# A change to a kernel

A Trainium2 kernel in raw Bass. Each change is traced through the code before it is run; then its result is given, and at the end why.

## The inputs

From the reference program:

~~~python
kernel_name = 'mk_seq_preln_d2_jaxref_r8_9b059a'
~~~

The reference program's inputs, by name, type and shape:

~~~text
L0_attn_x: bfloat16 [1, 2048, 256]
L0_attn_W_qkv: bfloat16 [256, 768]
L0_attn_b_qkv: bfloat16 [768]
L0_attn_W_out: bfloat16 [256, 256]
L0_attn_b_out: bfloat16 [256]
L0_ffn_router_w: float32 [2048, 256]
L0_ffn_router_b: float32 [2048]
L0_ffn_expert_w: float32 [8, 256, 256]
L0_ffn_expert_b: float32 [8, 256]
L1_attn_d_kv_w: float32 [64, 256]
L1_attn_d_kv_b: float32 [64]
L1_attn_u_k_w: float32 [2048, 64]
L1_attn_u_k_b: float32 [2048]
L1_attn_u_v_w: float32 [2048, 64]
L1_attn_u_v_b: float32 [2048]
L1_attn_d_q_w: float32 [64, 256]
L1_attn_d_q_b: float32 [64]
L1_attn_u_q_w: float32 [2048, 64]
L1_attn_u_q_b: float32 [2048]
L1_attn_qr_w: float32 [1024, 64]
L1_attn_qr_b: float32 [1024]
L1_attn_out_w: float32 [256, 2048]
L1_attn_out_b: float32 [256]
L1_ffn_SU_ug: float32 [256]
L1_ffn_SU_dp: float32 [1024]
L1_ffn_Wscale_ug: float32 [2048]
L1_ffn_Wscale_dp: float32 [256]
L1_ffn_W_up: float32 [1024, 256]
L1_ffn_W_gate: float32 [1024, 256]
L1_ffn_W_down: float32 [256, 1024]
~~~

## The kernel

This version passes the check below. Parts that the changes do not touch are left out, as marked.

~~~python
from contextlib import ExitStack
import concourse.bass as bass
from concourse import mybir
F32 = mybir.dt.float32
BF16 = mybir.dt.bfloat16
F32R = mybir.dt.float32r
ACT = mybir.ActivationFunctionType
ALU = mybir.AluOpType
AX_X = mybir.AxisListType.X
P = 128
BANK = 512
EPS = 1e-5
MASKED = -1e30
class Signal:
    def __init__(self, sem):
        self.sem, self.n, self.trip, self.per = sem, 0, None, 0
    def by(self, ins, step=1):
        ins.then_inc(self.sem, step)
        self.n += step
        return self.n
    def lift(self, eng):
        eng.sem_inc(self.sem, 1)
        self.n += 1
    def wait(self, eng, n=None):
        n = self.n if n is None else n
        eng.wait_ge(self.sem, n if self.trip is None else self.trip * self.per + n)
    def enter(self, trip, per):
        self.trip, self.per, self.start = trip, per, self.n
    def leave(self, trips):
        assert self.n - self.start == self.per, (self.n - self.start, self.per)
        self.n, self.trip = self.start + trips * self.per, None
def decoder_two_layers(nc, x_in, wqk, bqk, wv, bv, wout, bout, rwT, rb, ewT, eb,
# ... lines 33 to 35 left out
    T, D = x_in.shape[1], x_in.shape[2]
    NT, KD, NB = T // P, D // P, T // BANK
    NH = wqk.shape[1]
    HD = 16
    E, O = 8, D
    C = 64
    DH = 128
    INTER = wupT.shape[1]
    NI = INTER // P
    pe, dve, act, pool, sp = nc.tensor, nc.vector, nc.scalar, nc.gpsimd, nc.sync
    top = ExitStack()
    def sb(ctx, name, shape, dt=F32):
        return ctx.enter_context(nc.sbuf_tensor(name, shape, dt))
    def signal(name):
        return Signal(top.enter_context(nc.semaphore(name)))
    with top:
        psS = top.enter_context(nc.psum_tensor("psS", [P, 4 * BANK], F32))
        psT = [top.enter_context(nc.psum_tensor(f"psT{i}", [P, BANK], F32)) for i in range(2)]
        psO = top.enter_context(nc.psum_tensor("psO", [P, BANK], F32))
        psP = top.enter_context(nc.psum_tensor("psP", [P, BANK], F32))
        psTb = [t[:, :].bitcast(BF16) for t in psT]
        s_load0, s_load1, s_load2, s_load3 = (signal(f"s_load{i}") for i in range(4))
# ... lines 58 to 68 left out
        s_nm = signal("s_nm")
        s_exp = signal("s_exp")
        s_tr = signal("s_tr")
        s_te = signal("s_te")
        s_tea = signal("s_tea")
        s_pv = signal("s_pv")
# ... lines 75 to 88 left out
        def link(ins):
            s_dve.by(ins)
            s_dve.wait(dve)
        def load(sig, dst, src, eng=None):
            sig.by((eng or sp).dma_start(dst, src), 16)
        def broadcast(src):
            return src.partition_broadcast(P)
        ident = sb(top, "ident", [P, P])
# ... lines 97 to 139 left out
        def attend(tiles, per, idn, score, P2, PT, value, width, store):
            dt = F32 if per == 4 else BF16
            scored, normed = {}, {}
            def front(n):
# ... lines 144 to 146 left out
                for j in range(banks):
                    if n == 0:
                        s_exp.wait(pe)
                    elif j < -(-tiles[n - 1][1] // BANK):
                        s_exp.wait(pe, scored[n - 1][0] + j + 1)
                    s_sc.by(score(i, j, min(BANK, keys - j * BANK)))
                    w = min(BANK, keys - j * BANK)
# ... lines 154 to 156 left out
                if n >= 1:
                    s_exp.wait(dve, scored[n - 1][1])
                s_nm.by(dve.tensor_reduce(nmax[:, b:b + 1], pmax[:, 0:banks], AX_X, ALU.max, negate=True))
                return banks
            def exps(n, banks):
                b = n % 2
                i, keys = tiles[n]
                start = s_exp.n
                s_nm.wait(act)
                if n >= 2:
                    s_tr.wait(act, normed[n - 2][0])
                    s_on.wait(act, normed[n - 2][1])
                else:
                    s_tr.wait(act, self_tr[0])
                for j in range(banks):
                    w = min(BANK, keys - j * BANK)
# ... lines 173 to 175 left out
            def back(n, middle):
# ... lines 177 to 181 left out
                for q, (g0, cnt) in enumerate(groups):
                    s_exp.wait(pe, scored[n][1] if q == 0 else scored[n][0] + 1)
                    bank_free[q % 2][0].wait(pe, bank_free[q % 2][1])
                    bank = psT[q % 2][:, :] if per == 4 else psTb[q % 2]
# ... lines 186 to 192 left out
                    eng = act if use_act else dve
                    s_tr.wait(eng)
                    s_pv.wait(eng, pv_done[0])
                    src = bank[:, 0:cnt * P]
                    if use_act:
# ... lines 198 to 206 left out
                banks = -(-keys // BANK)
                s_exp.wait(dve, scored[n][1])
                link(dve.reduce_sum(rden[:, b:b + 1], den[:, b, 0:banks], AX_X))
                link(dve.reciprocal(rden[:, b:b + 1], rden[:, b:b + 1]))
                s_pv.wait(dve)
                s_on.by(dve.tensor_scalar(store(i), psO[:, b * width:(b + 1) * width], rden[:, b:b + 1], None, ALU.mult))
                normed[n] = (s_tr.n, s_on.n)
                pv_done[0] = s_pv.n
            def sums(n, q, groups, copied):
                g0, cnt = groups[q]
                b = n % 2
                copied[q][0].wait(pe, copied[q][1])
                if q == 0:
                    s_on.wait(pe, on_before[0])
                for m in range(cnt):
                    ins = pe.matmul(psO[:, b * width:(b + 1) * width], PT[:, q, m * P:(m + 1) * P], value(g0 + m),
                                    start=(g0 + m == 0), stop=(g0 + m == groups[-1][0] + groups[-1][1] - 1))
                if q == len(groups) - 1:
                    s_pv.by(ins)
                    on_before[0] = s_on.n + 1
# ... lines 227 to 240 left out
        nmax = sb(top, "nmax", [P, 2])
        den = sb(top, "den", [P, 2, 4])
        rden = sb(top, "rden", [P, 2])
        x1 = sb(first_layer, "x1", [P, NT, D], BF16)
        with ExitStack() as L:
# ... lines 246 to 261 left out
            PT = sb(L, "PT0", [P, 2, 8 * P], BF16)
# ... lines 263 to 323 left out
                def score(i, j, w):
                    last = (j + 1) * BANK >= (i + 1) * P
                    ins = pe.matmul(psS[:, j * BANK:j * BANK + w], qT[:, i * P:(i + 1) * P],
                                    kT[:, j * BANK:j * BANK + w], start=True, stop=not last)
                    if last:
                        ins = pe.matmul(psS[:, i * P:(i + 1) * P], identb[:, :], maskb[:, :], start=False, stop=True)
                    return ins
# ... lines 331 to 357 left out
        with ExitStack() as L:
            hB = sb(L, "hB", [P, NT, D], BF16)
            hBT = sb(L, "hBT", [P, KD, T], BF16)
            EO = E * O
# ... lines 362 to 374 left out
            csum = sb(L, "csum", [P, E])
            def split3(dst, src):
                for s in range(3):
                    link(dve.tensor_copy(dst[s], src))
                    if s < 2:
                        link(dve.tensor_tensor(src, src, dst[s], ALU.subtract))
# ... lines 381 to 390 left out
            to_features(hB, hBT, identb[:, :], BF16)
            def products(bank, t, parts, q, cols):
                for s in range(3):
                    for k in range(KD):
                        pe.matmul(bank, hBT[:, k, t * P:(t + 1) * P], parts[s][:, k, cols],
                                  start=(s == 0 and k == 0), stop=False)
                for s in range(3):
                    ins = pe.matmul(bank, onesb[:, :], b3[s][:, q, cols], start=False, stop=(s == 2))
                return ins
            def logits(t):
                s_lc.wait(pe)
                for j in range(4):
                    s_lg.by(products(psS[:, j * BANK:(j + 1) * BANK], t, rw3, 0, slice(j * BANK, (j + 1) * BANK)))
            def experts(t):
                s_mix.wait(pe)
                for j, bank in enumerate((psT[0], psT[1], psO, psP)):
                    s_ex.by(products(bank[:, :], t, ew3, 1, slice(j * BANK, (j + 1) * BANK)))
            logits(0)
            for t in range(NT):
# ... lines 410 to 426 left out
                link(dve.tensor_tensor(lo4[:, 3, :], lo4[:, 0, :], tmp[:, 0, :], ALU.max))
                s_gap.by(dve.tensor_tensor(gap[:, :], hi4[:, 3, :], lo4[:, 3, :], ALU.subtract))
                s_gap.wait(act)
                act.activation(w12[:, 0, :], gap[:, :], ACT.Sigmoid)
                s_sig.by(act.activation(w12[:, 1, :], gap[:, :], ACT.Sigmoid, scale=-1.0))
                best = hi4[:, 3:4, :].broadcast_to([P, E, O])
                second = lo4[:, 3:4, :].broadcast_to([P, E, O])
                dve.tensor_tensor(sel[:, :, 0, :], Lg[:, :, :], best, ALU.is_equal)
                link(dve.tensor_tensor(sel[:, :, 1, :], Lg[:, :, :], second, ALU.is_equal))
                s_sig.wait(dve)
                dve.tensor_tensor(sel[:, :, 0, :], sel[:, :, 0, :], w12[:, 0:1, :].broadcast_to([P, E, O]), ALU.mult)
                link(dve.tensor_tensor(sel[:, :, 1, :], sel[:, :, 1, :], w12[:, 1:2, :].broadcast_to([P, E, O]), ALU.mult))
                link(dve.tensor_reduce(csum[:, :], sel[:, :, :, :].rearrange("p e s o -> p e (s o)"), AX_X, ALU.add))
                for e in range(E):
                    bank = (psT[0], psT[1], psO, psP)[e // 2]
                    s_ex.wait(dve, 4 * t + e // 2 + 1)
                    prev = x1[:, t, :] if e == 0 else x2[:, t, :]
                    ins = dve.scalar_tensor_tensor(out=x2[:, t, :], in0=bank[:, (e % 2) * O:(e % 2 + 1) * O],
                                                   scalar=csum[:, e:e + 1], in1=prev, op0=ALU.mult, op1=ALU.add)
                    if e < E - 1:
                        link(ins)
# ... lines 448 to 451 left out
        with ExitStack() as L:
            SLOTS = NH + 1
            SCALE = float(DH + C) ** -0.5
            latent, rotary = slice(C, 2 * C), slice(0, C)
            lat_hi = sb(L, "lat_hi", [P, T], F32R)
            lat_lo = sb(L, "lat_lo", [P, T], F32R)
            kv_both = sb(L, "kv_both", [P, NT, 2 * C], F32R)
            BT = sb(L, "BT", [P, SLOTS, D])
            fold_hi = sb(L, "fold_hi", [C, SLOTS, C], F32R)
            fold_lo = sb(L, "fold_lo", [C, SLOTS, C], F32R)
            beta = sb(L, "beta", [P, SLOTS])
            qr_hi = [sb(L, f"qr_hi{r}", [P, SLOTS, C], F32R) for r in range(2)]
            qr_lo = [sb(L, f"qr_lo{r}", [P, SLOTS, C], F32R) for r in range(2)]
            br = [sb(L, f"br{r}", [P, SLOTS]) for r in range(2)]
            trig = sb(L, "trig", [P, T])
            load(s_load3, trig[:, :], c_trig)
            for r, src in enumerate((br1, br2)):
                for half in (rotary, latent):
                    load(s_load3, br[r][half, 0:NH], src)
            with ExitStack() as N:
                outw_s = sb(N, "outw_s", [P, NH, D])
                uv_s = sb(N, "uv_s", [P, NH, C])
                buv_s = sb(N, "buv_s", [P, NH])
                outb_s = sb(N, "outb_s", [P, D])
                blat_s = sb(N, "blat_s", [P, 1])
# ... lines 477 to 489 left out
                layernorm(x2, hC)
                to_features(hC, hCT, ident[:, :], F32)
                for j in range(NB):
                    for k in range(KD):
                        ins = pe.matmul(psS[:, j * BANK:(j + 1) * BANK], dlat_s[:, k, :], hCT[:, k, j * BANK:(j + 1) * BANK],
                                        start=(k == 0), stop=(k == KD - 1))
                s_mm.by(ins)
                s_mm.wait(dve)
                link(dve.tensor_scalar(latf, psS[:, :], blat_s[:, 0:1], None, ALU.add))
                link(dve.tensor_copy(lat_hi[:, :], latf))
                link(dve.tensor_tensor(lat_lo[:, :], latf, lat_hi[:, :].bitcast(F32), ALU.subtract))
                s_dve.wait(pe)
                for g in range(NT // 4):
                    s_ev.wait(pe)
                    for m in range(4):
                        ins = pe.transpose(psT[0][:, m * P:(m + 1) * P], latf[:, (4 * g + m) * P:(4 * g + m + 1) * P], ident[:, :])
                    s_mm.by(ins)
                    s_mm.wait(dve)
# ... lines 508 to 530 left out
            with ExitStack() as N:
# ... lines 532 to 537 left out
                load(s_load3, bq_s[:, :], bq)
                for r, src in enumerate((qr1T, qr2T)):
                    for half in (rotary, latent):
                        load(s_load3, qr_s[r][half, :, :], src)
                s_load3.wait(pe)
                s_load3.wait(dve)
                for r in range(2):
                    dve.tensor_scalar(qr_s[r][rotary, :, :], qr_s[r][rotary, :, :], SCALE, None, ALU.mult)
                    link(dve.tensor_scalar(br[r][rotary, 0:NH], br[r][rotary, 0:NH], SCALE, None, ALU.mult))
                    link(dve.tensor_copy(qr_hi[r][:, 0:NH, :], qr_s[r][:, :, :]))
                    link(dve.tensor_tensor(qr_lo[r][:, 0:NH, :], qr_s[r][:, :, :], qr_hi[r][:, 0:NH, :].bitcast(F32), ALU.subtract))
                for g in range(2):
                    bank = psT[g]
                    for m in range(8):
                        ins = pe.matmul(bank[0:C, m * C:(m + 1) * C], uq_s[:, 8 * g + m, :], uk_s[:, 8 * g + m, :],
                                        start=True, stop=True)
                    s_mm.by(ins)
                    s_mm.wait(dve)
                    heads = slice(8 * g, 8 * g + 8)
                    src = bank[0:C, :].rearrange("p (h c) -> p h c", c=C)
                    link(dve.tensor_copy(fold_hi[:, heads, :], src))
                    link(dve.tensor_tensor(fold_lo[:, heads, :], src, fold_hi[:, heads, :].bitcast(F32), ALU.subtract))
                for h in range(NH):
                    ins = pe.matmul(psP[0:C, h:h + 1], uk_s[:, h, :], bq_s[:, h:h + 1], start=True, stop=True)
                s_mm.by(ins)
                s_mm.wait(dve)
                link(dve.memset(beta[:, :], 0.0))
                link(dve.tensor_copy(beta[latent, 0:NH], psP[0:C, 0:NH]))
                link(dve.tensor_scalar(beta[latent, 0:NH], beta[latent, 0:NH], SCALE, None, ALU.mult))
                for row in (beta, *br):
                    dve.tensor_copy(row[:, NH:SLOTS], row[:, 0:1])
                for w in (fold_hi, fold_lo, *qr_hi, *qr_lo):
                    link(dve.tensor_copy(w[:, NH:SLOTS, :], w[:, 0:1, :].bitcast(F32)))
                for b in range(2):
                    dve.tensor_copy(qk_hi[b][latent, 1, :], lat_hi[latent, :].bitcast(F32))
                    link(dve.tensor_copy(qk_lo[b][latent, 1, :], lat_lo[latent, :].bitcast(F32)))
                nc.all_engine_barrier()
            wr_hi = [sb(L, f"wr_hi{r}", [P, P], F32R) for r in range(2)]
            wr_lo = [sb(L, f"wr_lo{r}", [P, P], F32R) for r in range(2)]
            fh = sb(L, "fh", [C, 2, C], F32R)
            fl = sb(L, "fl", [C, 2, C], F32R)
            rot = [sb(L, f"rot{r}", [C, 2, BANK]) for r in range(2)]
            qlat = sb(L, "qlat", [P, BANK])
            prob = sb(L, "prob", [P, 2, T])
            probT = sb(L, "probT", [P, NT, 2 * P], F32R)
            beta_h = sb(L, "beta_h", [P, 1])
            cT = sb(L, "cT", [P, P])
            part = sb(L, "part", [P, D])
            s_wt = signal("s_wt")
            s_pj = signal("s_pj")
            s_pd = signal("s_pd")
            s_qk = signal("s_qk")
            s_m0 = signal("s_m0")
            s_hi = signal("s_hi")
            s_lo = signal("s_lo")
            s_rd = signal("s_rd")
            s_ct = signal("s_ct")
            s_op = signal("s_op")
            s_aa = signal("s_aa")
            s_ac = signal("s_ac")
            s_pa = signal("s_pa")
            for w in (*wr_hi, *wr_lo):
                link(dve.tensor_scalar(w[:, :], ident[:, :], 0.0, None, ALU.mult))
            s_dve.wait(pool)
            for sig, eng in ((s_wt, pool), (s_qk, pool), (s_pj, pe), (s_op, pe), (s_pd, dve), (s_m0, dve), (s_hi, act),
                             (s_lo, dve), (s_rd, dve), (s_ct, dve), (s_ac, pool), (s_aa, act), (s_pa, act)):
                sig.lift(eng)
            def take_weights(slot):
                s_pj.wait(pool)
                s_pa.wait(pool)
                s_qk.wait(pool)
                s_ac.wait(pool)
                flat = lambda a: a.rearrange("p a n -> p (a n)")
                for r in range(2):
                    for w, src in ((wr_hi[r], qr_hi[r]), (wr_lo[r], qr_lo[r])):
                        for rows in (rotary, latent):
                            s_wt.wait(pool)
                            s_wt.by(pool.tensor_copy(w[rows, rows], flat(src[rows, slot, :])))
                for w, src in ((fh, fold_hi), (fl, fold_lo)):
                    s_wt.wait(pool)
                    s_wt.by(pool.tensor_copy(w[:, :, :], src[:, slot, :].broadcast_to([C, 2, C])))
                s_wt.wait(pool)
                s_wt.by(pool.tensor_copy(beta_h[:, :], beta[:, slot]))
            def project(piece, slot, b):
                j, kind = divmod(piece, 3)
                cols = slice(j * BANK, (j + 1) * BANK)
                s_aa.wait(pe)
                s_pa.wait(pe)
                s_pd.wait(pe)
                s_wt.wait(pe)
                if kind < 2:
                    pe.matmul(psP[:, :], wr_lo[kind][:, :], lat_hi[:, cols], start=True, stop=False)
                    pe.matmul(psP[:, :], wr_hi[kind][:, :], lat_lo[:, cols], start=False, stop=False)
                    s_pj.by(pe.matmul(psP[:, :], wr_hi[kind][:, :], lat_hi[:, cols], start=False, stop=True))
                else:
                    pe.matmul(psP[:, :], fl[:, :, :].rearrange("p a n -> p (a n)"), lat_hi[0:C, cols], start=True, stop=False)
                    pe.matmul(psP[:, :], fh[:, :, :].rearrange("p a n -> p (a n)"), lat_lo[0:C, cols], start=False, stop=False)
                    s_pj.by(pe.matmul(psP[:, :], fh[:, :, :].rearrange("p a n -> p (a n)"), lat_hi[0:C, cols], start=False, stop=True))
            def read_piece(piece, slot, b):
                j, kind = divmod(piece, 3)
                cols = slice(j * BANK, (j + 1) * BANK)
                eng = dve if kind < 2 else act
                s_pj.wait(eng)
                s_qk.wait(eng)
                if kind < 2:
                    for m, rows in enumerate((rotary, latent)):
                        ins = dve.scalar_tensor_tensor(out=rot[kind][:, m, :], in0=psP[rows, :], scalar=br[kind][rows, slot],
                                                       in1=trig[(rotary, latent)[kind], cols], op0=ALU.add, op1=ALU.mult)
                    s_pd.by(ins)
                else:
                    s_wt.wait(act)
                    act.activation(qlat[latent, :], psP[latent, :], ACT.Identity, bias=beta_h[latent, 0:1], scale=SCALE)
                    s_sc.wait(act)
                    s_pa.by(act.activation(qk_hi[b][latent, 0, cols], psP[latent, :], ACT.Identity, bias=beta_h[latent, 0:1],
                                           scale=SCALE))
                if kind == 0:
                    return
                (s_pd if kind == 1 else s_pa).wait(pool)
                s_sc.wait(pool)
                s_qk.wait(pool)
                s_ac.wait(pool)
                s_wt.wait(pool)
                if kind == 1:
                    hi, lo, whole = qk_hi[b][rotary, :, cols], qk_lo[b][rotary, :, cols], rot[0][:, :, :]
                    s_qk.by(pool.tensor_tensor(hi, whole, rot[1][:, :, :], ALU.add))
                    s_qk.wait(pool)
                    s_qk.by(pool.tensor_tensor(whole, whole, rot[1][:, :, :], ALU.add))
                    s_qk.wait(pool)
                else:
                    hi, lo, whole = qk_hi[b][latent, 0, cols], qk_lo[b][latent, 0, cols], qlat[latent, :]
                s_qk.by(pool.tensor_tensor(lo, whole, hi.bitcast(F32), ALU.subtract))
            tok = {}
            def scores(n, j):
                b, i = (n // NT) % 2, n % NT
                q, k = slice(i * P, (i + 1) * P), slice(j * BANK, (j + 1) * BANK)
                bank = psS[:, j * BANK:(j + 1) * BANK]
                s_exp.wait(pe, tok["exp"][j // 2])
                if i == 0 and j == 0:
                    s_qk.wait(pe)
                pe.matmul(bank, qk_lo[b][:, 0, q], qk_hi[b][:, 1, k], start=True, stop=False)
                pe.matmul(bank, qk_hi[b][:, 0, q], qk_lo[b][:, 1, k], start=False, stop=False)
                s_sc.by(pe.matmul(bank, qk_hi[b][:, 0, q], qk_hi[b][:, 1, k], start=False, stop=True))
            def half_max(n, half):
                s_sc.wait(dve)
                s_m0.by(dve.tensor_reduce(pmax[:, half:half + 1], psS[:, half * 2 * BANK:(half + 1) * 2 * BANK], AX_X, ALU.max))
            def row_max(n):
                s_m0.wait(dve)
                s_exp.wait(dve)
                s_nm.by(dve.tensor_reduce(nmax[:, n % 2:n % 2 + 1], pmax[:, 0:2], AX_X, ALU.max, negate=True))
            def exponentials(n):
                p = n % 2
                s_nm.wait(act)
                s_tr.wait(act, tok["tr"])
                s_rd.wait(act, tok["rd"])
                tok["exp"] = []
                for half in range(2):
                    cols = slice(half * 2 * BANK, (half + 1) * 2 * BANK)
                    tok["exp"].append(s_exp.by(act.activation(prob[:, p, cols], psS[:, cols], ACT.Exp, bias=nmax[:, p:p + 1],
                                                              scale=1.0, accum_out=den[:, p, half:half + 1])))
            def turn(n, g):
                p = n % 2
                bank = psT[g % 2][:, :]
                s_exp.wait(pe, tok["exp_now"][g // 2])
                s_lo.wait(pe, tok["lo"][g % 2])
                for m in range(4):
                    ins = pe.transpose(bank[:, m * P:(m + 1) * P], prob[:, p, (4 * g + m) * P:(4 * g + m + 1) * P], ident[:, :])
                s_tr.by(ins)
                src = bank.rearrange("p (m q) -> p m q", q=P)
                hi = probT[:, 4 * g:4 * g + 4, 0:P]
                s_tr.wait(act)
                s_pv.wait(act, tok["pv"][g])
                s_hi.by(act.copy(hi, src))
                return s_hi.n
            def low(g, hi_at):
                s_hi.wait(dve, hi_at)
                src = psT[g % 2][:, :].rearrange("p (m q) -> p m q", q=P)
                tok["lo"][g % 2] = s_lo.by(dve.tensor_tensor(probT[:, 4 * g:4 * g + 4, P:2 * P], src,
                                                             probT[:, 4 * g:4 * g + 4, 0:P].bitcast(F32), ALU.subtract))
            def context(n, g, lo_at):
                s_lo.wait(pe, lo_at)
                if g == 0:
                    s_ct.wait(pe)
                for m in range(4 * g, 4 * g + 4):
                    ins = pe.matmul(psO[:, 0:2 * P], kv_both[:, m, :], probT[:, m, :], start=(m == 0), stop=(m == NT - 1))
                tok["pv"][g] = s_pv.by(ins)
            def output(n, slot):
                i, p = n % NT, n % 2
                s_ct.wait(pe)
                s_pd.wait(pe)
                s_pa.wait(pe)
                s_op.by(pe.matmul(psP[:, 0:D], cT[:, :], BT[:, slot, :].rearrange("p a n -> p (a n)"), start=True, stop=True))
                s_op.wait(act)
                s_rd.wait(act)
                s_ac.wait(act)
                s_aa.by(act.activation(part[:, :], psP[:, 0:D], ACT.Copy, scale=rden[:, p:p + 1]))
                s_aa.wait(pool)
                s_qk.wait(pool)
                s_wt.wait(pool)
                s_ac.wait(pool)
                s_ac.by(pool.tensor_tensor(x2[:, i, :], x2[:, i, :], part[:, :], ALU.add))
            def step(n, this, before, nxt):
                i = n % NT
                piece = i - 1 if 1 <= i <= 12 else None
                tok["exp_now"] = tok["exp"]
                scores(n + 1, 0)
                scores(n + 1, 1)
                half_max(n + 1, 0)
                h0 = turn(n, 0)
                low(0, h0)
                l0 = s_lo.n
                output(n - 1, before if i == 0 else this)
                scores(n + 1, 2)
                h1 = turn(n, 1)
                scores(n + 1, 3)
                low(1, h1)
                l1 = s_lo.n
                half_max(n + 1, 1)
                row_max(n + 1)
                if piece is not None:
                    project(piece, nxt, (n // NT + 1) % 2)
                h2 = turn(n, 2)
                context(n, 0, l0)
                low(2, h2)
                l2 = s_lo.n
                h3 = turn(n, 3)
                tr_now = s_tr.n
                exponentials(n + 1)
                tok["tr"] = tr_now
                low(3, h3)
                l3 = s_lo.n
                if piece is not None:
                    read_piece(piece, nxt, (n // NT + 1) % 2)
                context(n, 1, l1)
                context(n, 2, l2)
                context(n, 3, l3)
                p = n % 2
                s_exp.wait(dve, tok["exp_now"][1])
                link(dve.reduce_sum(den[:, p, 2:3], den[:, p, 0:2], AX_X))
                tok["rd"] = s_rd.by(dve.reciprocal(rden[:, p:p + 1], den[:, p, 2:3]))
                s_pv.wait(dve)
                s_op.wait(dve)
                s_ct.by(dve.tensor_reduce(cT[:, :], psO[:, 0:2 * P].rearrange("p (s q) -> p q s", s=2), AX_X, ALU.add))
                if i == 0:
                    take_weights(nxt)
            first = slice(0, 1)
            take_weights(first)
            for piece in range(12):
                project(piece, first, 0)
                read_piece(piece, first, 0)
            tok.update(exp=[s_exp.n] * 2, tr=s_tr.n, rd=s_rd.n, lo=[s_lo.n] * 2, pv=[s_pv.n] * 4)
            for j in range(NB):
                scores(0, j)
                if j % 2:
                    half_max(0, j // 2)
            row_max(0)
            exponentials(0)
            tok["tr"] = s_tr.n
            s_rd.by(dve.memset(rden[:, :], 0.0))
            s_ct.by(dve.tensor_scalar(cT[:, :], ident[:, :], 0.0, None, ALU.mult))
            tok["rd"] = s_rd.n
            signals = (s_sc, s_exp, s_nm, s_pv, s_dve, s_tr, s_wt, s_pj, s_pd, s_pa, s_qk, s_m0, s_hi, s_lo, s_rd, s_ct,
                       s_op, s_aa, s_ac)
            PER_TILE = {s_sc: NB, s_exp: 2, s_nm: 1, s_pv: 4, s_dve: 1, s_tr: 4, s_m0: 2, s_hi: 4, s_lo: 4, s_rd: 1, s_ct: 1,
                        s_op: 1, s_aa: 1, s_ac: 1}
            PER_HEAD = {s_wt: 11, s_pj: 3 * NB, s_pd: 2 * NB, s_pa: NB, s_qk: 4 * NB}
            with nc.Fori(0, NH // 2) as pair:
                for sig in signals:
                    sig.enter(pair, 2 * NT * PER_TILE[sig] if sig in PER_TILE else 2 * PER_HEAD[sig])
                for n in range(2 * NT):
                    slot = [bass.ds(pair * 2 + n // NT + more, 1) for more in range(2)]
                    step(n, before=slot[0], this=slot[1], nxt=slot[1])
                for sig in signals:
                    sig.leave(NH // 2)
            output(2 * NT - 1, slice(NH, NH + 1))
            s_ac.wait(dve)
            nc.all_engine_barrier()
        with ExitStack() as L:
            hD = sb(L, "hD", [P, NT, D])
            hDT = sb(L, "hDT", [P, KD, T])
            had = sb(L, "had", [P, 2, P])
            wug = sb(L, "wug", [P, 2, KD, INTER])
            wdn = sb(L, "wdn", [P, NI, D])
            wugH = sb(L, "wugH", [P, 2, KD, INTER])
# ... lines 821 to 829 left out
            load(s_load4, had[:, :, :], c_had.rearrange("s p n -> p s n"))
            for u, w in enumerate((wupT, wgateT)):
                load(s_load4, wug[:, u, :, :], w.rearrange("(k p) n -> p k n", p=P))
            load(s_load4, wdn[:, :, :], wdownT.rearrange("(k p) n -> p k n", p=P))
# ... lines 834 to 839 left out
            s_load4.wait(act)
            link(dve.tensor_scalar(wsd[:, :], wsd[:, :], float(INTER) ** -0.5, None, ALU.mult))
            def minus(a, b):
                return bin(a & b).count("1") % 2
            for u in range(2):
                for k in range(KD):
                    for c in range(INTER // BANK):
                        s_ev.wait(pe)
                        cols = slice(c * BANK, (c + 1) * BANK)
                        for g in range(KD):
                            ins = pe.matmul(psO[:, :], had[:, minus(k, g), :], wug[:, u, g, cols], start=(g == 0), stop=(g == KD - 1))
                        s_mm.by(ins)
                        s_mm.wait(dve)
# ... lines 853 to 898 left out
def kernel(**inputs):
# ... lines 900 to 903 left out
    T, D = a["L0_attn_x"].shape[1:]
    NH, HD, C, DH, E = 16, 16, 64, 128, 8
    lay = {}
    lay["x"] = a["L0_attn_x"]
    W, b = a["L0_attn_W_qkv"], a["L0_attn_b_qkv"]
    wq, wk = W[:, 0:D].reshape(D, NH, HD), W[:, D:2 * D].reshape(D, NH, HD)
    lay["wqk"] = np.concatenate([wq, wq, wk], axis=2)
    bq, bk = b[0:D].reshape(NH, HD), b[D:2 * D].reshape(NH, HD)
    lay["bqk"] = np.concatenate([bq, bq, bk], axis=1).T
    lay["wv"], lay["bv"] = W[:, 2 * D:], b[2 * D:]
    lay["wout"], lay["bout"] = a["L0_attn_W_out"], a["L0_attn_b_out"]
    lay["rwT"] = a["L0_ffn_router_w"].reshape(D, E, D).transpose(2, 1, 0).reshape(D, E * D)
    lay["rb"] = a["L0_ffn_router_b"].reshape(D, E).T.reshape(1, E * D)
    lay["ewT"] = a["L0_ffn_expert_w"].transpose(2, 0, 1).reshape(D, E * D)
    lay["eb"] = a["L0_ffn_expert_b"].reshape(1, E * D)
    lay["dlatT"] = np.concatenate([a["L1_attn_d_q_w"], a["L1_attn_d_kv_w"]], axis=0).T
    lay["blat"] = np.concatenate([a["L1_attn_d_q_b"], a["L1_attn_d_kv_b"]]).reshape(2 * C, 1)
    lay["uq"], lay["uk"] = a["L1_attn_u_q_w"], a["L1_attn_u_k_w"]
    lay["bq"] = a["L1_attn_u_q_b"].reshape(NH, DH).T
    lay["uv"], lay["buv"] = a["L1_attn_u_v_w"], a["L1_attn_u_v_b"].reshape(NH, DH).T
    qr = a["L1_attn_qr_w"].reshape(NH, C // 2, 2, C)
    qb = a["L1_attn_qr_b"].reshape(NH, C // 2, 2)
    even_odd = qr.transpose(3, 0, 2, 1)
    lay["qr1T"] = even_odd.reshape(C, NH, C)
    lay["qr2T"] = even_odd[:, :, ::-1].reshape(C, NH, C)
    eo = qb.transpose(2, 1, 0)
    lay["br1"], lay["br2"] = eo.reshape(C, NH), eo[::-1].reshape(C, NH)
    lay["outwT"], lay["outb"] = a["L1_attn_out_w"].T, a["L1_attn_out_b"]
    lay["su_ug"] = a["L1_ffn_SU_ug"].reshape(-1, P).T
    lay["su_dp"] = a["L1_ffn_SU_dp"].reshape(-1, P).T
    lay["ws_ug"] = a["L1_ffn_Wscale_ug"].reshape(2, -1, P).transpose(2, 0, 1)
    lay["ws_dp"] = a["L1_ffn_Wscale_dp"]
    lay["wupT"], lay["wgateT"] = a["L1_ffn_W_up"].T, a["L1_ffn_W_gate"].T
    lay["wdownT"] = a["L1_ffn_W_down"].T
    lay["ident"] = np.eye(P, dtype=np.float32)
    lay["mask"] = np.triu(np.full((P, P), MASKED, np.float32), 1)
    had = np.ones((1, 1), np.float32)
    while had.shape[0] < P:
        had = np.block([[had, had], [had, -had]]).astype(np.float32)
    lay["had"] = np.stack([had, -had])
    freq = (1.0 / np.float32(10000.0) ** (np.arange(0, C, 2, dtype=np.float32) / np.float32(C))).astype(np.float32)
    angle = (freq[:, None] * np.arange(T, dtype=np.float32)[None, :]).astype(np.float32)
    cos, sin = np.cos(angle), np.sin(angle)
    lay["trig"] = np.concatenate([cos, cos, -sin, sin]).astype(np.float32)
    nc = bacc.Bacc("TRN2", target_bir_lowering=False, num_devices=1)
    arrays, args = {}, []
    for name, v in lay.items():
        v = np.ascontiguousarray(v)
        arrays[f"in_{name}"] = v
        args.append(nc.dram_tensor(f"in_{name}", v.shape, mybir.dt.from_np(v.dtype), kind="ExternalInput").ap())
    out = nc.dram_tensor("out_x", (1, T, D), F32, kind="ExternalOutput").ap()
    decoder_two_layers(nc, *args, out)
    r = run(nc, [arrays], core_ids=[0])
    return r.results[0]["out_x"]
~~~

## The check

Each version is built for the chip and then run in the instruction-level simulator with its race detector on. The run must end, and the outputs must be finite and agree with the reference within bounds. A version can fail by a data race, a semaphore race, a deadlock, NaN or inf, wrong values, a read of memory that it has not written, or a refusal by the build. The simulator fills memory that was never written with NaN and refuses most reads of bytes that still belong to an earlier tile. The race detector takes semaphore waits and drains, with what follows from them, as order. Queue order serves between TensorE's matmuls and transposes, except in the row-tile case below; on another engine it does not order a compute instruction's write after an earlier compute instruction's read, whatever the distance. It also counts as data races, when nothing orders them, two engines on one PSUM bank and 32-partition quadrant, reads included; two matmuls from different row tiles of one tiling mode into one bank and quadrant; and two Pool instructions in which different Q7 cores both read or both write the same 16 partitions, the cores being counted from each operand's start partition. A wait on an engine's compute instruction covers its earlier compute instructions. Most reads of SBUF or PSUM bytes last written under another tensor's name are refused, padding included.

## Change 1, to the kernel above

~~~diff
--- before.py
+++ after.py
@@ -463,8 +463,9 @@
             qr_hi = [sb(L, f"qr_hi{r}", [P, SLOTS, C], F32R) for r in range(2)]
             qr_lo = [sb(L, f"qr_lo{r}", [P, SLOTS, C], F32R) for r in range(2)]
             br = [sb(L, f"br{r}", [P, SLOTS]) for r in range(2)]
-            trig = sb(L, "trig", [P, T])
-            load(s_load3, trig[:, :], c_trig)
+            trig = sb(L, "trig", [P, 2, T])
+            for half in (rotary, latent):
+                load(s_load3, trig[half, :, :], c_trig.rearrange("r p n -> p r n"))
             for r, src in enumerate((br1, br2)):
                 for half in (rotary, latent):
                     load(s_load3, br[r][half, 0:NH], src)
@@ -576,8 +577,9 @@
             wr_lo = [sb(L, f"wr_lo{r}", [P, P], F32R) for r in range(2)]
             fh = sb(L, "fh", [C, 2, C], F32R)
             fl = sb(L, "fl", [C, 2, C], F32R)
-            rot = [sb(L, f"rot{r}", [C, 2, BANK]) for r in range(2)]
-            qlat = sb(L, "qlat", [P, BANK])
+            rot = [sb(L, f"rot{r}", [P, BANK]) for r in range(2)]
+            whole = sb(L, "whole", [C, BANK])
+            qlat = rot[1]
             prob = sb(L, "prob", [P, 2, T])
             probT = sb(L, "probT", [P, NT, 2 * P], F32R)
             beta_h = sb(L, "beta_h", [P, 1])
@@ -602,6 +604,7 @@
             for sig, eng in ((s_wt, pool), (s_qk, pool), (s_pj, pe), (s_op, pe), (s_pd, dve), (s_m0, dve), (s_hi, act),
                              (s_lo, dve), (s_rd, dve), (s_ct, dve), (s_ac, pool), (s_aa, act), (s_pa, act)):
                 sig.lift(eng)
+            s_hi.lift(act)
             def take_weights(slot):
                 s_pj.wait(pool)
                 s_pa.wait(pool)
@@ -640,10 +643,8 @@
                 s_pj.wait(eng)
                 s_qk.wait(eng)
                 if kind < 2:
-                    for m, rows in enumerate((rotary, latent)):
-                        ins = dve.scalar_tensor_tensor(out=rot[kind][:, m, :], in0=psP[rows, :], scalar=br[kind][rows, slot],
-                                                       in1=trig[(rotary, latent)[kind], cols], op0=ALU.add, op1=ALU.mult)
-                    s_pd.by(ins)
+                    s_pd.by(dve.scalar_tensor_tensor(out=rot[kind][:, :], in0=psP[:, :], scalar=br[kind][:, slot],
+                                                     in1=trig[:, kind, cols], op0=ALU.add, op1=ALU.mult))
                 else:
                     s_wt.wait(act)
                     act.activation(qlat[latent, :], psP[latent, :], ACT.Identity, bias=beta_h[latent, 0:1], scale=SCALE)
@@ -658,14 +659,16 @@
                 s_ac.wait(pool)
                 s_wt.wait(pool)
                 if kind == 1:
-                    hi, lo, whole = qk_hi[b][rotary, :, cols], qk_lo[b][rotary, :, cols], rot[0][:, :, :]
-                    s_qk.by(pool.tensor_tensor(hi, whole, rot[1][:, :, :], ALU.add))
-                    s_qk.wait(pool)
-                    s_qk.by(pool.tensor_tensor(whole, whole, rot[1][:, :, :], ALU.add))
-                    s_qk.wait(pool)
+                    for m, rows in enumerate((rotary, latent)):
+                        hi, lo = qk_hi[b][rotary, m, cols], qk_lo[b][rotary, m, cols]
+                        for dst in (hi, whole[:, :]):
+                            s_qk.wait(pool)
+                            s_qk.by(pool.tensor_tensor(dst, rot[0][rows, :], rot[1][rows, :], ALU.add))
+                        s_qk.wait(pool)
+                        s_qk.by(pool.tensor_tensor(lo, whole[:, :], hi.bitcast(F32), ALU.subtract))
                 else:
-                    hi, lo, whole = qk_hi[b][latent, 0, cols], qk_lo[b][latent, 0, cols], qlat[latent, :]
-                s_qk.by(pool.tensor_tensor(lo, whole, hi.bitcast(F32), ALU.subtract))
+                    s_qk.by(pool.tensor_tensor(qk_lo[b][latent, 0, cols], qlat[latent, :],
+                                               qk_hi[b][latent, 0, cols].bitcast(F32), ALU.subtract))
             tok = {}
             def scores(n, j):
                 b, i = (n // NT) % 2, n % NT
@@ -684,42 +687,50 @@
                 s_m0.wait(dve)
                 s_exp.wait(dve)
                 s_nm.by(dve.tensor_reduce(nmax[:, n % 2:n % 2 + 1], pmax[:, 0:2], AX_X, ALU.max, negate=True))
-            def exponentials(n):
+            def exponentials(n, half):
                 p = n % 2
-                s_nm.wait(act)
-                s_tr.wait(act, tok["tr"])
-                s_rd.wait(act, tok["rd"])
-                tok["exp"] = []
-                for half in range(2):
-                    cols = slice(half * 2 * BANK, (half + 1) * 2 * BANK)
-                    tok["exp"].append(s_exp.by(act.activation(prob[:, p, cols], psS[:, cols], ACT.Exp, bias=nmax[:, p:p + 1],
-                                                              scale=1.0, accum_out=den[:, p, half:half + 1])))
+                if half == 0:
+                    s_nm.wait(act)
+                    s_tr.wait(act, tok["tr"])
+                    s_rd.wait(act, tok["rd"])
+                cols = slice(half * 2 * BANK, (half + 1) * 2 * BANK)
+                tok["exp"][half] = s_exp.by(act.activation(prob[:, p, cols], psS[:, cols], ACT.Exp, bias=nmax[:, p:p + 1],
+                                                           scale=1.0, accum_out=den[:, p, half:half + 1]))
             def turn(n, g):
-                p = n % 2
                 bank = psT[g % 2][:, :]
                 s_exp.wait(pe, tok["exp_now"][g // 2])
                 s_lo.wait(pe, tok["lo"][g % 2])
                 for m in range(4):
-                    ins = pe.transpose(bank[:, m * P:(m + 1) * P], prob[:, p, (4 * g + m) * P:(4 * g + m + 1) * P], ident[:, :])
-                s_tr.by(ins)
-                src = bank.rearrange("p (m q) -> p m q", q=P)
-                hi = probT[:, 4 * g:4 * g + 4, 0:P]
-                s_tr.wait(act)
+                    ins = pe.transpose(bank[:, m * P:(m + 1) * P], prob[:, n % 2, (4 * g + m) * P:(4 * g + m + 1) * P],
+                                       ident[:, :])
+                tok["turned"][g] = s_tr.by(ins)
+            def high(g):
+                s_tr.wait(act, tok["turned"][g])
                 s_pv.wait(act, tok["pv"][g])
-                s_hi.by(act.copy(hi, src))
-                return s_hi.n
-            def low(g, hi_at):
-                s_hi.wait(dve, hi_at)
+                tok["hi"][g] = s_hi.by(act.copy(probT[:, 4 * g:4 * g + 4, 0:P],
+                                                psT[g % 2][:, :].rearrange("p (m q) -> p m q", q=P)))
+            def low(g):
+                s_hi.wait(dve, tok["hi"][g])
                 src = psT[g % 2][:, :].rearrange("p (m q) -> p m q", q=P)
-                tok["lo"][g % 2] = s_lo.by(dve.tensor_tensor(probT[:, 4 * g:4 * g + 4, P:2 * P], src,
-                                                             probT[:, 4 * g:4 * g + 4, 0:P].bitcast(F32), ALU.subtract))
-            def context(n, g, lo_at):
-                s_lo.wait(pe, lo_at)
+                tok["lo"][g % 2] = tok["low"][g] = s_lo.by(
+                    dve.tensor_tensor(probT[:, 4 * g:4 * g + 4, P:2 * P], src,
+                                      probT[:, 4 * g:4 * g + 4, 0:P].bitcast(F32), ALU.subtract))
+            def context(g):
+                s_lo.wait(pe, tok["low"][g])
                 if g == 0:
                     s_ct.wait(pe)
                 for m in range(4 * g, 4 * g + 4):
                     ins = pe.matmul(psO[:, 0:2 * P], kv_both[:, m, :], probT[:, m, :], start=(m == 0), stop=(m == NT - 1))
                 tok["pv"][g] = s_pv.by(ins)
+            def invert(n):
+                p = n % 2
+                s_exp.wait(dve, tok["exp_now"][1])
+                link(dve.reduce_sum(den[:, p, 2:3], den[:, p, 0:2], AX_X))
+                tok["rd"] = s_rd.by(dve.reciprocal(rden[:, p:p + 1], den[:, p, 2:3]))
+            def take_context():
+                s_pv.wait(dve)
+                s_op.wait(dve)
+                s_ct.by(dve.tensor_reduce(cT[:, :], psO[:, 0:2 * P].rearrange("p (s q) -> p q s", s=2), AX_X, ALU.add))
             def output(n, slot):
                 i, p = n % NT, n % 2
                 s_ct.wait(pe)
@@ -738,45 +749,38 @@
             def step(n, this, before, nxt):
                 i = n % NT
                 piece = i - 1 if 1 <= i <= 12 else None
-                tok["exp_now"] = tok["exp"]
+                tok["exp_now"], tok["tr"] = list(tok["exp"]), s_tr.n
+                low(2)
+                low(3)
                 scores(n + 1, 0)
                 scores(n + 1, 1)
                 half_max(n + 1, 0)
-                h0 = turn(n, 0)
-                low(0, h0)
-                l0 = s_lo.n
+                turn(n, 0)
+                high(0)
+                low(0)
+                context(2)
+                scores(n + 1, 2)
+                context(3)
+                take_context()
+                scores(n + 1, 3)
                 output(n - 1, before if i == 0 else this)
-                scores(n + 1, 2)
-                h1 = turn(n, 1)
-                scores(n + 1, 3)
-                low(1, h1)
-                l1 = s_lo.n
                 half_max(n + 1, 1)
                 row_max(n + 1)
+                turn(n, 1)
+                high(1)
+                low(1)
+                exponentials(n + 1, 0)
+                turn(n, 2)
+                high(2)
                 if piece is not None:
                     project(piece, nxt, (n // NT + 1) % 2)
-                h2 = turn(n, 2)
-                context(n, 0, l0)
-                low(2, h2)
-                l2 = s_lo.n
-                h3 = turn(n, 3)
-                tr_now = s_tr.n
-                exponentials(n + 1)
-                tok["tr"] = tr_now
-                low(3, h3)
-                l3 = s_lo.n
-                if piece is not None:
                     read_piece(piece, nxt, (n // NT + 1) % 2)
-                context(n, 1, l1)
-                context(n, 2, l2)
-                context(n, 3, l3)
-                p = n % 2
-                s_exp.wait(dve, tok["exp_now"][1])
-                link(dve.reduce_sum(den[:, p, 2:3], den[:, p, 0:2], AX_X))
-                tok["rd"] = s_rd.by(dve.reciprocal(rden[:, p:p + 1], den[:, p, 2:3]))
-                s_pv.wait(dve)
-                s_op.wait(dve)
-                s_ct.by(dve.tensor_reduce(cT[:, :], psO[:, 0:2 * P].rearrange("p (s q) -> p q s", s=2), AX_X, ALU.add))
+                exponentials(n + 1, 1)
+                context(0)
+                context(1)
+                turn(n, 3)
+                high(3)
+                invert(n)
                 if i == 0:
                     take_weights(nxt)
             first = slice(0, 1)
@@ -784,22 +788,31 @@
             for piece in range(12):
                 project(piece, first, 0)
                 read_piece(piece, first, 0)
-            tok.update(exp=[s_exp.n] * 2, tr=s_tr.n, rd=s_rd.n, lo=[s_lo.n] * 2, pv=[s_pv.n] * 4)
+            for bank in psT:
+                s_ct.by(dve.memset(bank[:, :], 0.0))
+            for part_of in range(2):
+                s_lo.by(dve.tensor_scalar(probT[:, :, part_of * P:(part_of + 1) * P], ident[:, None, :].broadcast_to([P, NT, P]),
+                                          0.0, None, ALU.mult))
+            s_rd.by(dve.memset(rden[:, :], 0.0))
+            s_lo.wait(dve)
+            s_rd.wait(dve)
+            s_ct.wait(dve)
+            tok.update(exp=[s_exp.n] * 2, tr=s_tr.n, rd=s_rd.n, turned=[0] * 4, low=[s_lo.n] * 4, lo=[s_lo.n] * 2,
+                       hi=[0, 0, s_hi.n - 1, s_hi.n], pv=[0] * 4)
+            context(0)
+            context(1)
             for j in range(NB):
                 scores(0, j)
                 if j % 2:
                     half_max(0, j // 2)
             row_max(0)
-            exponentials(0)
-            tok["tr"] = s_tr.n
-            s_rd.by(dve.memset(rden[:, :], 0.0))
-            s_ct.by(dve.tensor_scalar(cT[:, :], ident[:, :], 0.0, None, ALU.mult))
-            tok["rd"] = s_rd.n
+            exponentials(0, 0)
+            exponentials(0, 1)
             signals = (s_sc, s_exp, s_nm, s_pv, s_dve, s_tr, s_wt, s_pj, s_pd, s_pa, s_qk, s_m0, s_hi, s_lo, s_rd, s_ct,
                        s_op, s_aa, s_ac)
             PER_TILE = {s_sc: NB, s_exp: 2, s_nm: 1, s_pv: 4, s_dve: 1, s_tr: 4, s_m0: 2, s_hi: 4, s_lo: 4, s_rd: 1, s_ct: 1,
                         s_op: 1, s_aa: 1, s_ac: 1}
-            PER_HEAD = {s_wt: 11, s_pj: 3 * NB, s_pd: 2 * NB, s_pa: NB, s_qk: 4 * NB}
+            PER_HEAD = {s_wt: 11, s_pj: 3 * NB, s_pd: 2 * NB, s_pa: NB, s_qk: 7 * NB}
             with nc.Fori(0, NH // 2) as pair:
                 for sig in signals:
                     sig.enter(pair, 2 * NT * PER_TILE[sig] if sig in PER_TILE else 2 * PER_HEAD[sig])
@@ -808,6 +821,12 @@
                     step(n, before=slot[0], this=slot[1], nxt=slot[1])
                 for sig in signals:
                     sig.leave(NH // 2)
+            tok["hi"] = [0, 0, s_hi.n - 1, s_hi.n]
+            low(2)
+            low(3)
+            context(2)
+            context(3)
+            take_context()
             output(2 * NT - 1, slice(NH, NH + 1))
             s_ac.wait(dve)
             nc.all_engine_barrier()
@@ -944,7 +963,7 @@
     freq = (1.0 / np.float32(10000.0) ** (np.arange(0, C, 2, dtype=np.float32) / np.float32(C))).astype(np.float32)
     angle = (freq[:, None] * np.arange(T, dtype=np.float32)[None, :]).astype(np.float32)
     cos, sin = np.cos(angle), np.sin(angle)
-    lay["trig"] = np.concatenate([cos, cos, -sin, sin]).astype(np.float32)
+    lay["trig"] = np.stack([np.concatenate([cos, cos]), np.concatenate([-sin, sin])]).astype(np.float32)
     nc = bacc.Bacc("TRN2", target_bir_lowering=False, num_devices=1)
     arrays, args = {}, []
     for name, v in lay.items():
~~~

### Trace

1. The hunks in order.
 - `trig` becomes `[P, 2, T]`, loaded by two DMAs on `s_load3`.
 - `rot` becomes two `[P, BANK]` tiles, `whole` `[C, BANK]` is new, and `qlat` becomes `rot[1]`.
 - `s_hi.lift(act)` is issued a second time.
 - `read_piece` kinds 0/1 become one DVE instruction on 128 partitions.
 - The Pool part of kind 1 becomes six instructions on `s_qk`.
 - `exponentials`, `turn`, `high`, `low`, `context`, `invert` and `take_context` are split, with values kept in `tok`.
 - `step` is reordered: groups 2 and 3 of a tile finish in the next step (psT, psO, `probT`).
 - The prologue zeroes psT, `probT` and `rden` and runs contexts 0 and 1. `s_qk` per head becomes `7 * NB`.
 - An epilogue follows the loop, and the host `trig` becomes a stack.

2. `trig` contents. `cos` is [32, 2048], so each concatenation is [64, 2048] and the stack is [2, 64, 2048]. `rearrange("r p n -> p r n")` gives [64, 2, 2048], matching `trig[half, :, :]` in both halves. Plane 0 is cos,cos and plane 1 is -sin,sin. The old operand was rows `(rotary, latent)[kind]` for both m, which `trig[:, kind, cols]` now gives on both halves. `s_load3.wait(dve)` comes later and covers the added 16.

3. Space, since `trig` grows. psS columns used as E*O = 2048 give D = 256, KD = 2, NT = 16, T = 2048. Growth is 8192 for `trig`; rot and qlat go from 10240 to 4096 + 2048. Net is +4096 bytes. A sum per partition:
 - x2 16384, lat 16384, kv_both 8192, BT 17408: 58368.
 - fold 8704, qr 17408, trig 16384: 100864.
 - qk_hi/qk_lo, four of 16384 if [P,2,T]: 166400.
 - prob 16384, probT 16384, wr 2048, fh/fl 1024: 202240.
 - rot 4096, whole 2048, cT 512, part 1024, ident 512: 210432.
 - small ones (beta, br, den, nmax and the like) about 300.
 The Trainium skill's SBUF page gives about 208 KiB usable, 212992. Some 2200 bytes remain for bf16 constants in left-out lines. The declarations of x2 and qk are left out, so this is an estimate, but it fits.

4. Aliasing `qlat = rot[1]`. Can ACT overwrite `rot[1][latent]` while Pool still reads it? Kind 2 has `s_qk.wait(eng)` with eng = act, at the full count, which includes the six kind 1 instructions. In reverse, DVE writes `rot[1]` in the next kind 1 after `s_qk.wait(dve)`, which covers Pool's kind 2 subtract, itself behind `s_pa.wait(pool)`. Both directions are ordered.

5. DVE kind 0/1: psP is the only PSUM input; `trig` and `br` start at partition 0, so quadrants agree. `br` rows 0:64 are the q half and 64:128 the k half, and rot now keeps them there. One `s_pd` per piece gives 8 per head, as `2 * NB` says.

6. Pool kind 1. For m = 0: hi, whole, lo; for m = 1 the inputs start at partition 64 and the output at 0. Core 0 then reads partitions 64-79, which core 4 reads in the `x2` add. Is each such pair separated? `s_ac.wait(pool)`, `s_wt.wait(pool)` and an `s_qk.wait(pool)` precede the block; every later instruction inside has its own `s_qk.wait(pool)`; `output` and `take_weights` wait on `s_qk`. The check asks for order here, and this semaphore wait gives it. The subtract takes `whole` at 0 and hi at 0. `whole` is written at m = 1 only after the m = 0 subtract is waited. Name scope: no assignment to `whole` remains in `read_piece`, so the closure tile is meant. Count: 6 + 1 = 7 per j, 28 per head, equal to `7 * NB`; `leave` holds.

7. Loop-carried counts. A wait emits trip*per + n, so a prologue value must sit at the same distance from the start as the last trip's value sits from its end.
 - `s_hi`: two lifts give start 2 and `hi=[0, 0, 1, 2]`. A step ends with high(2), high(3) as its last two increments: end-1, end. Match.
 - `s_pv`: step order is 2, 3, 0, 1. The prologue runs 0, 1, so pv[0] = start-1 and pv[1] = start. Match. pv[2] and pv[3] are set by contexts 2 and 3 before high(2) and high(3) use them.
 - `s_exp`: halves 0, 1 last in both. Match. `tok["exp_now"]` is a copied list, so the in-place update does not disturb it.
 - `tok["rd"]` = start; invert is once per step. Match.
 - `lo` and `low` entries are renewed in each step before use: lo[0] by low(2) before turn 0, by low(0) before turn 2.
 Per step: 4 s_lo, 4 s_hi, 4 s_tr, 4 s_pv, 1 s_ct, 1 s_rd, 1 s_dve, 2 s_exp. These fit `PER_TILE`.

8. Step 0 by hand, pair 0. low(2) waits s_hi >= 1 and reads psT[0], zeroed by memset, with `s_ct.wait(dve)` after it; `probT` is zero behind `s_lo.wait(dve)`. The prologue's context(0) opens psO with start at m = 0, contexts 2 and 3 close it, all zeros. take_context writes `cT` = 0 before its first read; output(-1) multiplies by rden[1] = 0, set by memset. Thus 0 is added to x2 and no NaN enters.

9. Middle step n = 5. turn 0 writes psT[0] after low(2) of tile 4, which follows high(2). high(0) writes probT group 0 after pv[0], context(0) of step 4. context(0) of tile 5 waits full `s_ct`, including this step's take_context, so psO is read before being restarted. The group stays open across steps, but nothing else writes psO. `cT`: take_context has `s_op.wait(dve)`, covering output(3). exponentials(6) overwrite prob[0] of tile 4; `tok["tr"]` is taken at the step's start, after turn(4, 3). den[0] is covered by `tok["rd"]` from invert(4).

10. psP: output has no `s_aa.wait(pe)`. Can matmul output(4) hit psP while ACT reads it for output(3)? In step 5 PE has passed turn 0's wait on low(2), which waits high(2) of step 4; ACT issued the output(3) activation before that copy, and a wait on an engine's compute instruction covers its earlier compute instructions. Ordered. project waits s_aa itself.

11. rden[1] in invert(5) against output(3)'s read: `s_exp.wait(dve, tok["exp_now"][1])` names exp(5, 1), issued in step 4 after that activation. Ordered. den[:, p, 2] follows from exp(5, 0) waiting s_rd of invert(3). pmax: scores(6, 1) comes after scores(6, 0), which waits exp(5, 0), and that waits row_max(5). nmax: row_max waits full s_exp.

12. Deadlock. PE: scores 0,1, turn 0, ctx 2, scores 2, ctx 3, scores 3, output, turn 1, turn 2, project, ctx 0,1, turn 3. DVE: low 2,3, max 0, low 0, take_context, max 1, row_max, low 1, rot, invert. ACT: high 0, output copy, high 1, exp 0, high 2, piece, exp 1, high 3. Each wait points to an earlier emission, so no cycle exists.

13. Last: after `leave`, hi is reset to [0, 0, n-1, n]; low(2), low(3), contexts 2, 3, take_context and output(31) finish tile 31 with rden[1] from invert(31). At n = 31, scores(32, 0) waits full `s_qk` and uses b = 0, the buffer filled in steps 17-28.

14. `ident[:, None, :].broadcast_to([P, NT, P])` is a zero-step read for DVE, 128 partitions from dim 0; the output is rounded into F32R `probT`. Whether the handle accepts `None` is the builder's matter, but it is ordinary indexing.

15. Weighing: no fault was found. The riskiest new access is low(2)/low(3) at the start of a step on psT carried over the loop's back edge, closed by `s_hi.wait(dve, tok["hi"][g])` with the doubled lift. Residual doubt is the SBUF total, whose declarations are partly left out. The forecast is a pass.

Verdict before the run: it passes the check (chance of passing: 85 in 100).

### Result

The version passed the check.

## Why change 1 passed

A near version failed with a data race:

~~~text
PsumBankConflict: PSUM bank conflict (core 0): DVE READ(psT0) and the earlier PE WRITE(psT0) both use PSUM bank 4, partitions 0-31, and nothing orders them: the earlier instruction is PE instruction #18948 and engine DVE is only synchronized with PE instructions through #18944.
Prior Instruction I-11623 :  PE Matmult out=[dt.float32@psT0_set+384:[[512, 128], [1, 128]]] in=[dt.float32@ident_set:[[128, 128], [1, 128]], dt.float32@prob_set+3456:[[4096, 128], [1, 128]]] start_tensor_calc=True stop_tensor_calc=True is_transpose=True tile_size=(128, 128) tile_position=(0, 0)  update:S[s_tr]++1
[cut]
~~~

From that version to this one:

~~~diff
--- before.py
+++ after.py
@@ -822,4 +822,5 @@
                 for sig in signals:
                     sig.leave(NH // 2)
+            tok["hi"] = [0, 0, s_hi.n - 1, s_hi.n]
             low(2)
             low(3)
~~~

Groups 2 and 3 of a tile now finish one step later, so the last tile finishes after `nc.Fori`. Inside the loop, `Signal.wait` adds `self.trip * self.per` to a stored number. `leave` sets `trip` to None, so a stored number is then used as it stands.

`s_hi` starts at 2 and has `per` = 128. The last step leaves 129 and 130 in `tok["hi"]`, while the true counts after eight trips are 1025 and 1026. The added line `tok["hi"] = [0, 0, s_hi.n - 1, s_hi.n]` supplies these.

The near version lacks only that line, so `low(2)` waits for 129, a count reached in the first trip. The message fits. `psT0_set+384` is m = 3. `prob_set+3456` is 2048 + 1408, meaning p = 1 and block 11, which is `turn(n, 2)` with m = 3 for the last tile. The DVE read is likely `low(2)`. Without the wait on `high(2)`, DVE had no later tie to PE than #18944, and the transpose is #18948.

The deciding rule is the builder class in the code (`wait`, `leave`). The conflict rule is in the message and on the Trainium skill's PSUM page. `context(2)` and `context(3)` are safe because `low` renews `tok["low"]` first.

On a chip. No chip run of this version is shown, and a pass in the simulator leaves that open.

The trace in hindsight. The forecast was right. Step 13 meets the deciding line, "`hi` is reset to [0, 0, n-1, n]", but does not say that a stale 130 would stand in for 1026. Step 7 checks the loop-carried distances correctly, and step 15 places the main risk at the back edge rather than at the exit from the loop, where the near version broke. Step 3 rested on left-out declarations and step 14 on a guess about `None` indexing; the passing build settles both for this kernel. The pass in the simulator also agrees with steps 6, 10 and 11 on the Pool, psP and `rden` orders.

To carry over. When work carried from one loop step to the next is finished after the loop, check each stored semaphore target used there: a number relative to the trip must be replaced by the full count once the trip offset is dropped.
